# A change to a kernel

A Trainium2 kernel in Tile. Each change is traced through the code before it is run; then its result is given, and at the end why.

## The inputs

From the reference program:

~~~python
kernel_name = 'mk_gnn_preln_d4_gnn_r16_a962d7'
~~~

The reference program's inputs, by name, type and shape:

~~~text
x: float32 [6250, 128]
src: int32 [100000]
dst: int32 [100000]
edge_attr_3: float32 [100000, 3]
L0_gnn_W1: float32 [128, 128]
L0_gnn_b1: float32 [128]
L0_gnn_W2: float32 [128, 128]
L0_gnn_b2: float32 [128]
L2_gnn_W: float32 [128, 128]
L2_gnn_b: float32 [128]
L3_gnn_W1: float32 [131, 128]
L3_gnn_b1: float32 [128]
L3_gnn_W2: float32 [128, 128]
L3_gnn_b2: float32 [128]
L3_gnn_gamma: float32 [128]
L3_gnn_beta: float32 [128]
~~~

## The kernel

This version passes the check below. Parts that the changes do not touch are left out, as marked.

~~~python
from contextlib import ExitStack
import concourse.bass as bass
import concourse.tile as tile
from concourse import mybir
from concourse.masks import make_identity
F32 = mybir.dt.float32
F16 = mybir.dt.float16
I32 = mybir.dt.int32
AF = mybir.ActivationFunctionType
ALU = mybir.AluOpType
AX = mybir.AxisListType
PSUM = bass.MemoryType.PSUM
DRAM = bass.MemoryType.DRAM
P = 128
N = 6250
E = 100000
NC = 49
NP = NC * P
NT = 784
NTR = 782
GT = 16
NG = NT // GT
PAD = 48
GW = 224
CAPS = 8
# ... lines 26 to 31 stand in the diff
LNMAX = 11.5
TSC = 1024.0
WN = 5
SB = 250
SBW = SB // WN
NW = N // WN
DENSE = (4250, 4750, 4750)
XA = max(DENSE)
class Gnn:
    def __init__(self, ctx, tc, io):
        self.ctx, self.tc, self.nc, self.io = ctx, tc, tc.nc, io
# ... lines 43 to 49 stand in the diff
        nc.scalar.dma_start(self.srcT, io["srcT"])
        def row(name):
            t = cp.tile([P, P], F32, name=name)
            nc.scalar.dma_start(t, io[name].to_broadcast([P, P]))
            return t
        def mat(name, ap, k=P):
            t = cp.tile([k, P], F32, name=name)
            nc.scalar.dma_start(t, ap)
            return t
        self.eps = cp.tile([P, 1], F32, name="eps")
        nc.gpsimd.memset(self.eps, EPS)
        self.ones = cp.tile([P, P], F32, name="ones")
        nc.gpsimd.memset(self.ones, 1.0)
        self.ident = cp.tile([P, P], F32, name="ident")
        make_identity(nc, self.ident)
        self.ident16 = cp.tile([P, P], F16, name="ident16")
        nc.vector.tensor_copy(self.ident16, self.ident)
        ci = tmp.tile([P, 256], I32, name="ci")
        nc.gpsimd.iota(ci, pattern=[[1, 256]], base=0, channel_multiplier=0)
        self.iota = cp.tile([P, 256], F32, name="iota")
        nc.vector.tensor_copy(self.iota, ci)
        self.iota16 = cp.tile([P, 256], F16, name="iota16")
        nc.vector.tensor_copy(self.iota16, ci)
        pi = cp.tile([P, 1], I32, name="pi")
        nc.gpsimd.iota(pi, pattern=[[1, 1]], base=0, channel_multiplier=1)
        self.iotap = cp.tile([P, 1], F32, name="iotap")
        nc.vector.tensor_copy(self.iotap, pi)
        self.zrow = cp.tile([P, GW], F16, name="zrow")
        nc.gpsimd.memset(self.zrow, 0.0)
        base = tmp.tile([P, NT], I32, name="base")
        nc.gpsimd.iota(base, pattern=[[32, NT // 4], [0, 4]], base=-PAD, channel_multiplier=0)
        self.dl = cp.tile([P, NT], F32, name="dl")
# ... lines 82 to 93 left out
        for k, (sh, least) in enumerate(((1, 0), (P, WN))):
            f1 = tmp.tile([ST, FQ], I32, name="f1")
            nc.sync.dma_start(f1, flat[sh:sh + E].rearrange("(p q) -> p q", q=FQ))
            nc.gpsimd.memset(bad[:, 1 + k:2 + k], 0.0)
            df = tmp.tile([ST, FQ], F32, name="df")
            nc.vector.tensor_sub(df, f1, f0)
            nc.vector.tensor_reduce(bad[:ST, 1 + k:2 + k], df, axis=AX.X, op=ALU.min)
            nc.vector.tensor_scalar(bad[:ST, 1 + k:2 + k], bad[:ST, 1 + k:2 + k], least - 0.5, None, op0=ALU.is_lt)
        nc.vector.tensor_reduce(bad[:, 3:4], bad[:, 0:3], axis=AX.X, op=ALU.add)
        pf = self.psn.tile([P, P], F32, name="pn")
        nc.tensor.matmul(pf[0:1, 0:1], bad[:, 3:4], self.ones[:, 0:1], start=True, stop=True)
        self.flag = cp.tile([1, 1], I32, name="flag")
        nc.vector.tensor_copy(self.flag, pf[0:1, 0:1])
        self.w01, self.b01 = mat("w01", io["w01"]), row("b01")
        self.w02, self.b02 = mat("w02", io["w02"]), row("b02")
        self.w2, self.b2 = mat("w2", io["w2"]), row("b2")
        self.w31a, self.w31b = mat("w31a", io["w31"][:P, :]), mat("w31b", io["w31"][P:P + 3, :], 3)
        self.b31 = row("b31")
        self.w32, self.b32 = mat("w32", io["w32"]), row("b32")
        self.gam, self.bet = row("gam"), row("bet")
        self.deg = cp.tile([P, NC], F32, name="deg")
        self.dinv = cp.tile([P, NC], F32, name="dinv")
# ... lines 116 to 121 stand in the diff
        self.nc.sync.dma_start(x, self.xd[k][c * P:(c + 1) * P, :])
        return x
    def store_x(self, k, c, x):
        self.nc.scalar.dma_start(self.xd[k][c * P:(c + 1) * P, :], x)
    def layernorm(self, out, x):
        nc, nd = self.nc, self.nd
        st = nd.tile([P, 6], F32, name="st")
        nc.vector.bn_stats(st, x)
        mv = nd.tile([P, 2], F32, name="mv")
        nc.vector.bn_aggr(mv, st)
        sd = nd.tile([P, 1], F32, name="sd")
        nc.scalar.activation(sd, mv[:, 1:2], AF.Sqrt, bias=self.eps)
# ... lines 134 to 143 stand in the diff
        nc.scalar.activation(sq, v, AF.Square)
        ss = nd.tile([P, CAPS], F32, name="ss")
        nc.vector.tensor_reduce(ss, sq.rearrange("p (c d) -> p c d", d=DC), axis=AX.X, op=ALU.add)
        nr = nd.tile([P, CAPS], F32, name="nr")
        nc.scalar.activation(nr, ss, AF.Sqrt)
        nc.vector.tensor_scalar(nr, nr, 1e-12, 1.0 / sc, op0=ALU.max, op1=ALU.mult)
        rn = nd.tile([P, CAPS], F32, name="rn")
        nc.vector.reciprocal(rn, nr)
        nc.vector.tensor_mul(out.rearrange("p (c d) -> p c d", d=DC),
                             v.rearrange("p (c d) -> p c d", d=DC),
                             rn.unsqueeze(2).to_broadcast([P, CAPS, DC]))
    def store(self, k, c, t):
        self.nc.sync.dma_start(self.tab[k][c * P:(c + 1) * P, :], t)
    def put(self, k, c, v):
        if not self.split:
# ... lines 159 to 165 stand in the diff
    def degrees(self):
        nc, cp = self.nc, self.cp
        sd = cp.tile([P, NC], F32, name="dsq")
        nc.scalar.activation(sd, self.deg, AF.Sqrt, bias=self.ones[:, 0:1])
        nc.vector.reciprocal(self.dinv, sd)
        nc.vector.tensor_scalar(self.isz, self.deg, 0.5, None, op0=ALU.is_lt)
        dm = cp.tile([P, NC], F32, name="dm")
        nc.vector.tensor_scalar(dm, self.deg, 1.0, None, op0=ALU.max)
        nc.vector.reciprocal(self.rdeg, dm)
        if not self.split:
            self.d_up0 = self.d_dn0 = self.d_up1 = self.d_dn1 = self.dinv
            self.rd_dn = self.rdeg
            return
        def times(name, t, k):
            o = cp.tile([P, NC], F32, name=name)
            nc.vector.tensor_scalar(o, t, k, None, op0=ALU.mult)
            return o
        self.d_up0, self.d_dn0 = times("d_up0", self.dinv, TSC), times("d_dn0", self.dinv, 1.0 / TSC)
        self.rd_dn = times("rd_dn", self.rdeg, 1.0 / TSC)
        aw, ab = self.nd.tile([P, P], F32, name="sq"), self.nd.tile([P, P], F32, name="lny")
        nc.scalar.activation(aw, self.w01, AF.Abs)
        nc.scalar.activation(ab, self.b01, AF.Abs)
        pw = self.psn.tile([P, P], F32, name="pn")
        nc.tensor.matmul(pw, self.ones, aw, start=True, stop=True)
        nc.vector.scalar_tensor_tensor(ab, pw, LNMAX, ab, op0=ALU.mult, op1=ALU.add)
        m = self.nd.tile([P, 1], F32, name="sd")
        nc.vector.tensor_reduce(m, ab, axis=AX.X, op=ALU.max)
        nc.vector.tensor_scalar(m, m, 1e-30, 2.0 ** -15, op0=ALU.max, op1=ALU.mult)
        r = self.nd.tile([P, 1], F32, name="rs")
        nc.vector.reciprocal(r, m)
        up, dn = cp.tile([P, 1], I32, name="sc_up"), cp.tile([P, 1], I32, name="sc_dn")
# ... lines 197 to 202 stand in the diff
        self.put(0, c, v)
    def fin_gcn1(self, c, aT):
        nc, nd = self.nc, self.nd
        pn = self.psn.tile([P, P], F32, name="pn")
        nc.tensor.matmul(pn, aT, self.w01, start=True, stop=True)
        y = nd.tile([P, P], F32, name="y")
        nc.vector.scalar_tensor_tensor(y, pn, self.d_dn0[:, c:c + 1], self.b01, op0=ALU.mult, op1=ALU.add)
        v = nd.tile([P, P], F32, name="v")
        nc.scalar.mul(v, y, self.d_up1[:, c:c + 1])
        self.put(1, c, v)
    def fin_gcn2(self, c, aT):
        nc, nd = self.nc, self.nd
        x = self.load_x(0, c)
        pn = self.psn.tile([P, P], F32, name="pn")
        nc.tensor.matmul(pn, aT, self.w02, start=True, stop=True)
        y = nd.tile([P, P], F32, name="y")
        nc.vector.scalar_tensor_tensor(y, pn, self.d_dn1[:, c:c + 1], self.b02, op0=ALU.mult, op1=ALU.add)
        nc.vector.tensor_add(x, x, y)
        self.store_x(1, c, x)
        h = nd.tile([P, P], F32, name="hh")
        self.ln_relu(h, x)
        xc = nd.tile([P, P], F32, name="xc") if self.split else self.h[c]
# ... lines 225 to 241 stand in the diff
        pn = self.psn.tile([P, P], F32, name="pn")
        nc.tensor.matmul(pn, aT, self.w2, start=True, stop=True)
        y = nd.tile([P, P], F32, name="y")
# ... lines 245 to 253 stand in the diff
        nc.tensor.matmul(pg, hT, self.w31a, start=True, stop=True)
        gt = nd.tile([P, P], F32, name="gt")
        nc.vector.tensor_add(gt, pg, self.b31)
        self.store(4, c, gt)
    def fin_mlp(self, c, aT):
        nc, nd = self.nc, self.nd
        x = self.load_x(3, c)
# ... lines 261 to 267 stand in the diff
        self.layernorm(z, y)
        nc.vector.tensor_mul(z, z, self.gam)
        nc.vector.tensor_add(z, z, self.bet)
        o = nd.tile([P, P], F32, name="o")
        nc.vector.tensor_add(o, z, x)
        nc.scalar.dma_start(self.io["out"][c * P:(c + 1) * P, :], o)
    def fast(self):
# ... lines 275 to 297 stand in the diff
        nc = self.nc
        HW = 14
        lo = dp.tile([P, NT], I32, name="lo")
        nc.vector.tensor_single_scalar(lo, self.dstT, 15, op=ALU.bitwise_and)
        hi = dp.tile([P, NT], I32, name="hi")
        nc.vector.tensor_single_scalar(hi, self.dstT, 4, op=ALU.logical_shift_right)
        lof, hif = dp.tile([P, NT], F16, name="lof"), dp.tile([P, NT], F16, name="hif")
        nc.vector.tensor_copy(lof, lo)
        hb = dp.tile([P, NT], I32, name="hb")
        nc.gpsimd.iota(hb, pattern=[[8, NG], [0, GT]], base=-3, channel_multiplier=0)
        nc.vector.tensor_sub(hif, hi, hb)
        sel = dp.tile([16, 240], F32, name="sel")
        nc.gpsimd.memset(sel, 0.0)
        nc.gpsimd.affine_select(out=sel, in_=sel, pattern=[[-1, 240]], compare_op=ALU.not_equal,
                                fill=1.0, base=112, channel_multiplier=1)
        zero = dp.tile([P, 512], F16, name="zero")
        nc.vector.memset(zero, 0.0)
        pd = psd.tile([P, 512], F32, name="pd")
        nc.tensor.matmul(pd[:16, :], zero[:, :16], zero, start=True, stop=False, skip_group_check=True)
        B = 112
        for t0 in range(0, NT, B):
            ol = dp.tile([P, B, 16], F16, name="ol", bufs=2)
            nc.vector.tensor_tensor(ol, lof[:, t0:t0 + B].unsqueeze(2).to_broadcast([P, B, 16]),
                                    self.iota16[:, :16].unsqueeze(1).to_broadcast([P, B, 16]), op=ALU.is_equal)
            oh = dp.tile([P, B, HW], F16, name="ohh", bufs=2)
            nc.vector.tensor_tensor(oh, hif[:, t0:t0 + B].unsqueeze(2).to_broadcast([P, B, HW]),
                                    self.iota16[:, :HW].unsqueeze(1).to_broadcast([P, B, HW]), op=ALU.is_equal)
            for j in range(B):
                g = (t0 + j) // GT
                nc.tensor.matmul(pd[:16, 8 * g:8 * g + HW], ol[:, j, :], oh[:, j, :], start=False,
                                 stop=(t0 + j == NT - 1), skip_group_check=True)
        ds_ = dp.tile([16, 8 * NC], F32, name="ds")
        nc.vector.tensor_copy(ds_, pd[:16, 3:3 + 8 * NC])
        d3 = ds_.rearrange("l (c j) -> l c j", j=8)
        pn = self.psn.tile([P, P], F32, name="pn")
        for j in range(8):
            nc.tensor.matmul(pn[:, :NC], sel[:, 112 - 16 * j:240 - 16 * j], d3[:, :, j],
                             start=(j == 0), stop=(j == 7))
        nc.vector.tensor_copy(self.deg, pn[:, :NC])
        self.degrees()
        QW = NW // ST
        pt = self.psn.tile([P, P], F32, name="pn")
        nc.tensor.transpose(pt[:NC, :], self.deg, self.ident)
        dT = dp.tile([NC, P], F32, name="dT")
        nc.vector.tensor_copy(dT, pt[:NC, :])
        dd = self.dr.tile([NC, P], F32, name="degd")
        nc.sync.dma_start(dd, dT)
        dw = dp.tile([ST, QW, WN], F32, name="dw")
        nc.sync.dma_start(dw.rearrange("p k d -> p (k d)"),
                          dd.rearrange("a b -> (a b)")[0:N].rearrange("(p k) -> p k", p=ST))
        cw = dp.tile([ST, QW], F32, name="cw")
        nc.vector.tensor_reduce(cw, dw, axis=AX.X, op=ALU.add)
        cs = dp.tile([ST, QW + 1], F32, name="cs")
# ... lines 351 to 353 left out
        before = dp.tile([ST, ST], F32, name="bef")
# ... lines 355 to 357 left out
        pb = self.psn.tile([P, P], F32, name="pn")
        nc.tensor.matmul(pb[:ST, 0:1], before, cs[:, QW:QW + 1], start=True, stop=True)
        of = dp.tile([ST, QW], F32, name="of")
        nc.vector.tensor_scalar(of, cs[:, :QW], pb[:ST, 0:1], None, op0=ALU.add)
        self.woff = self.cp.tile([ST, QW], I32, name="woff")
        nc.vector.tensor_copy(self.woff, of)
    def window_columns(self, wp):
# ... lines 365 to 372 left out
        for k in range(QW):
# ... lines 374 to 379 left out
            nc.vector.tensor_scalar(out, d, WN - 0.5, 1000.0, op0=ALU.is_gt, op1=ALU.mult)
# ... lines 381 to 384 left out
            nc.vector.scalar_tensor_tensor(cc, hi, float(WN), d, op0=ALU.mult, op1=ALU.add)
# ... lines 386 to 389 left out
            for v, o in ((cc, self.wcc), (lf, self.wlo)):
                pt = self.psn.tile([P, P], F32, name="pn")
                nc.tensor.transpose(pt[:, :ST], v, self.ident[:ST, :ST])
                nc.scalar.copy(o[:, :, k], pt[:, :ST])
    def windows_and_sum(self):
        with self.tc.tile_pool(name="win", bufs=1) as wp, \
                self.tc.tile_pool(name="psw", bufs=2, space=PSUM) as self.psw, \
                self.tc.tile_pool(name="woh", bufs=6) as self.wop:
            self.window_columns(wp)
            self.fast_sum(0, DENSE[0], self.fin_gcn1, make=True)
    def count_block(self, pool, b):
        nc = self.nc
        a = pool.tile([P, NC, SB], F16, name="a")
        CW = NC * WN
        for j in range(0, SBW, 2):
            pw = self.psw.tile([P, 2, NC, WN], F32, name="pw")
            for i in range(2):
                w = b * SBW + j + i
                q, k = divmod(w, NW // ST)
                ol = self.wop.tile([P, P], F16, name="wol")
                nc.vector.tensor_scalar(ol, self.iota16[:, :P], self.wlo[:, q, k:k + 1], None, op0=ALU.is_equal)
                oc = self.wop.tile([P, CW], F16, name="woc")
                nc.vector.tensor_scalar(oc, self.iota16[:, :CW], self.wcc[:, q, k:k + 1], None, op0=ALU.is_equal)
                nc.tensor.matmul(pw[:, i, :, :].rearrange("p h d -> p (h d)"), ol, oc, start=True, stop=True)
            dst = a[:, :, WN * j:WN * (j + 2)].rearrange("p h (i d) -> p h i d", d=WN)
            nc.scalar.copy(dst, pw.rearrange("p i h d -> p h i d"))
        nc.sync.dma_start(self.amat[b], a.rearrange("p h d -> p (h d)"))
        return a
    def gather(self, out, table, t):
        self.nc.gpsimd.indirect_dma_start(
            out=out, out_offset=None, in_=table,
            in_offset=bass.IndirectOffsetOnAxis(ap=self.srcT[:, t:t + 1], axis=0))
    def onehot(self, pool, t, dt=F32):
        oh = pool.tile([P, P], dt, name="oh")
        self.nc.vector.tensor_scalar(oh, (self.iota if dt == F32 else self.iota16)[:, :P], self.dl[:, t:t + 1],
                                     None, op0=ALU.is_equal)
        return oh
    def open_group(self):
        pg = self.psg.tile([P, GW], F32, name="pg")
        self.nc.tensor.matmul(pg, self.zrow[:, :P], self.zrow[:, :GW], start=True, stop=False, skip_group_check=True)
        return pg
    def scatter(self, pg, j, msg, oh, last=False):
        o = 32 * (j // 4)
        self.nc.tensor.matmul(pg[:, o:o + P], msg, oh, start=False, stop=last, skip_group_check=True)
    def fast_sum(self, k, X, fin, make=False):
        nc, tc = self.nc, self.tc
        with tc.tile_pool(name="acc", bufs=1) as ap, tc.tile_pool(name="amat", bufs=2) as mp, \
                tc.tile_pool(name="rows", bufs=16) as rp, tc.tile_pool(name="oh", bufs=8) as op, \
                tc.tile_pool(name="psa", bufs=2, space=PSUM) as psa, \
                tc.tile_pool(name="psg", bufs=2, space=PSUM) as self.psg:
            acc = ap.tile([P, NP], F32, name="acc")
            state = {"dense": 0, "rest": X, "done": 0}
            def advance():
                while state["done"] < NC:
                    c = state["done"]
                    s, e = c * P, (c + 1) * P
                    if (e > X or e <= state["dense"]) and (e <= X or e <= state["rest"]) and \
                            (s >= X or min(e, X) <= state["dense"]):
                        fin(c, acc[:, s:e])
# ... lines 449 to 451 left out
            def own(ps, c, s, e):
                z = self.zp[c]
                if k == 3:
                    z = rp.tile([P, 2, P], F16, name="own", bufs=3)
                    nc.vector.tensor_scalar(z, self.zp[c], self.isz[:, c:c + 1], None, op0=ALU.mult)
                for i in range(2):
                    nc.tensor.matmul(ps, z[:, i, :], self.ident16[:, s:e], start=False, stop=(i == 1), skip_group_check=True)
            def dense(b):
                if make:
                    a = self.count_block(mp, b)
                else:
                    a = mp.tile([P, NC, SB], F16, name="a")
# ... lines 464 to 466 left out
                ps = psa.tile([P, SB], F32, name="ps")
                for h in range(NC):
                    for i in range(2):
                        nc.tensor.matmul(ps, self.zp[h][:, i, :], a[:, h, :], start=(h == 0 and i == 0), stop=False,
                                         skip_group_check=True)
                n = b * SB
                while n < (b + 1) * SB:
                    c = n // P
                    e = min((c + 1) * P, (b + 1) * SB)
                    own(ps[:, n - b * SB:e - b * SB], c, n - c * P, e - c * P)
                    n = e
                nc.scalar.copy(acc[:, b * SB:(b + 1) * SB], ps)
                state["dense"] = (b + 1) * SB
            def gathered():
                upto = X
                for g in range(max(0, (X - 177) // P), NG):
                    if P * g + 176 <= X:
                        continue
                    pg = self.open_group()
                    for j in range(GT):
                        t = g * GT + j
                        if t >= NTR or 32 * (t // 4) + 80 <= X:
                            continue
                        r = rp.tile([P, 2, P], F16, name="r")
                        self.gather(r.rearrange("p a b -> p (a b)"), self.tabs[k], t)
                        oh = self.onehot(op, t, F16)
                        self.scatter(pg, j, r[:, 0, :], oh)
                        self.scatter(pg, j, r[:, 1, :], oh)
                        yield
                    own(pg[:, PAD:PAD + P], g, 0, P)
                    e = min(P * g + 176, NP)
                    o = P * g - PAD
                    s = max(o, X)
                    if s < upto:
                        nc.vector.tensor_add(acc[:, s:upto], acc[:, s:upto], pg[:, s - o:upto - o])
                    nc.scalar.copy(acc[:, upto:e], pg[:, upto - o:e - o])
                    upto = e
                    state["rest"] = NP if g == NG - 1 else P * g + 80
# ... lines 505 to 509 left out
            for b in range(nb):
                while fed < per * (b + 0.5):
# ... lines 512 to 518 left out
    def fast_mlp(self):
        nc, tc = self.nc, self.tc
        with tc.tile_pool(name="acc", bufs=3) as self.ap, tc.tile_pool(name="rows", bufs=4) as rp, \
                tc.tile_pool(name="oh", bufs=8) as op, tc.tile_pool(name="pse", bufs=3, space=PSUM) as pse, \
                tc.tile_pool(name="psg", bufs=3, space=PSUM) as self.psg:
            st = {"name": 0}
            for g in range(NG):
                pg = self.open_group()
                at = rp.tile([3, GT * P], F32, name="at", bufs=3)
                nc.sync.dma_start(at, self.io["attrT"][:, g * GT * P:(g + 1) * GT * P])
                for q in range(GT // 4):
                    r = rp.tile([P, 4, P], F32, name="r4")
                    pe = pse.tile([P, 4, P], F32, name="pe")
                    n = min(4, NTR - g * GT - q * 4)
                    for i in range(n):
                        j = q * 4 + i
                        self.gather(r[:, i, :], self.tab[4], g * GT + j)
                        nc.tensor.matmul(pe[:, i, :], at[:, j * P:(j + 1) * P], self.w31b, start=True, stop=True)
                    s = rp.tile([P, 4, P], F32, name="s4")
                    nc.vector.tensor_add(s[:, :n, :], r[:, :n, :], pe[:, :n, :])
                    m = rp.tile([P, 4, P], F32, name="m4")
                    nc.scalar.activation(m[:, :n, :], s[:, :n, :], AF.Gelu)
                    for i in range(n):
                        j = q * 4 + i
                        self.scatter(pg, j, m[:, i, :], self.onehot(op, g * GT + j), last=(j == GT - 1 or g * GT + j == NTR - 1))
                self.collect(g, pg, st, self.fin_mlp)
    def collect(self, g, pg, st, fin):
        nc, k = self.nc, st["name"]
        a = self.ap.tile([P, P + 48], F32, name=f"a{k}", bufs=3)
        nc.scalar.copy(a, pg[:, PAD:GW])
        if g > 0:
            b = st["acc"]
            nc.vector.tensor_add(b[:, 80:128], b[:, 80:128], pg[:, 0:48])
            nc.vector.tensor_add(a[:, 0:48], a[:, 0:48], b[:, 128:176])
            fin(g - 1, b[:, :P])
        st["acc"] = a
        if g == NG - 1:
            fin(g, a[:, :P])
    def fast_route(self):
        nc, tc = self.nc, self.tc
        UR = PAD + NP + 2 * P
        with ExitStack() as ctx:
            dloc = self.dr.tile([P, NT], F16, name="dloc")
            with tc.tile_pool(name="flat", bufs=1) as fp:
                fl = fp.tile([P, NT], I32, name="fl")
                nc.sync.dma_start(fl, self.io["dstE"].rearrange("a b -> (a b)")[0:NT * P].rearrange("(p q) -> p q", p=P))
                fb = fp.tile([P, NT], I32, name="fb")
                nc.gpsimd.iota(fb, pattern=[[1, NT]], base=0, channel_multiplier=NT)
                nc.vector.tensor_single_scalar(fb, fb, 9, op=ALU.logical_shift_right)
                ff = fp.tile([P, NT], F32, name="ff")
                nc.vector.tensor_scalar(ff, fb, -32.0, float(PAD), op0=ALU.mult, op1=ALU.add)
                fh = fp.tile([P, NT], F16, name="fh")
                nc.vector.tensor_add(fh, ff, fl)
# ... lines 572 to 578 stand in the diff
            self.psg = ctx.enter_context(tc.tile_pool(name="psg", bufs=2, space=PSUM))
            uts = [self.dr.tile([UR, 2 * P], F16, name=f"ut{s}") for s in range(3)]
            zpad = rp.tile([P, 2 * P], F16, name="zpad", bufs=1)
            nc.vector.memset(zpad, 0.0)
            for ut in uts:
                nc.sync.dma_start(ut[0:PAD, :], zpad[:PAD, :])
                for k in range(2):
                    nc.sync.dma_start(ut[PAD + NP + k * P:PAD + NP + (k + 1) * P, :], zpad)
            def put_u(s, c, us):
                b = rp.tile([P, 2, P], F16, name="ub")
                nc.scalar.copy(b[:, 0, :], us)
# ... lines 590 to 598 stand in the diff
            def fin(s, c, aT):
                pn = self.psn.tile([P, P], F32, name="pn")
                nc.tensor.transpose(pn, aT, self.ident)
                u = rp.tile([P, P], F32, name="us")
                if s < 2:
                    self.capnorm(u, pn, USC)
                    put_u(s + 1, c, u)
# ... lines 606 to 626 stand in the diff
                    nc.sync.dma_start(uw.rearrange("p a b -> p (a b)"), uts[s][r0:r0 + P, :])
# ... lines 628 to 672 stand in the diff
                tc.tile_pool(name="sps", bufs=2, space=PSUM) as ps:
            agg = self.dr.tile([NP + P, P], F32, name="agg")
            utab = self.dr.tile([NP, P], F32, name="utab")
            zero = s1.tile([P, P], F32, name="szero")
            nc.vector.memset(zero, 0.0)
            ti = s1.tile([P, 1], I32, name="sti")
            nc.gpsimd.iota(ti, pattern=[[1, 1]], base=TRASH, channel_multiplier=1)
            trash = s1.tile([P, 1], F32, name="strash")
            nc.vector.tensor_copy(trash, ti)
            low = s1.tile([ST, ST], F32, name="slow")
            nc.gpsimd.memset(low, 1.0)
            nc.gpsimd.affine_select(out=low, in_=low, pattern=[[-1, ST]], compare_op=ALU.is_gt,
                                    fill=0.0, base=0, channel_multiplier=1)
            def edges(make):
                nc.sync.dma_start(agg.rearrange("(k p) d -> p k d", p=P),
                                  zero.unsqueeze(1).to_broadcast([P, NC + 1, P]))
                with tc.For_i(0, E // ST, 1) as t:
                    si = sp.tile([ST, 1], I32, name="si")
                    nc.sync.dma_start(si, self.io["srcE"][bass.ds(t * ST, ST), :])
# ... lines 692 to 694 left out
                    nc.scalar.dma_start(dr_, self.io["dstE"][bass.ds(t * ST, ST), :].rearrange("a b -> b a").to_broadcast([ST, ST]))
# ... lines 696 to 701 left out
                    nc.vector.tensor_scalar(same, drf, df, None, op0=ALU.is_equal)
                    pm = ps.tile([P, P], F32, name="pm")
# ... lines 704 to 706 left out
                    before = sp.tile([ST, ST], F32, name="before")
                    nc.vector.tensor_mul(before, same, low)
                    cnt = sp.tile([ST, 1], F32, name="cnt")
                    nc.vector.tensor_reduce(cnt, before, axis=AX.X, op=ALU.add)
                    nc.vector.tensor_scalar(cnt, cnt, 0.5, None, op0=ALU.is_lt)
                    ix = sp.tile([ST, 1], F32, name="ixf")
                    nc.vector.tensor_sub(ix, df, trash[:ST])
                    nc.vector.tensor_mul(ix, ix, cnt)
                    nc.vector.tensor_add(ix, ix, trash[:ST])
                    ii = sp.tile([ST, 1], I32, name="ixi")
                    nc.vector.tensor_copy(ii, ix)
                    nc.gpsimd.indirect_dma_start(out=agg, out_offset=bass.IndirectOffsetOnAxis(ap=ii[:, 0:1], axis=0),
                                                 in_=xs, in_offset=None, compute_op=ALU.add)
            def rows(table, ix, name):
                r = sp.tile([ST, P], F32, name=name)
                nc.gpsimd.indirect_dma_start(out=r, out_offset=None, in_=table,
                                             in_offset=bass.IndirectOffsetOnAxis(ap=ix[:, 0:1], axis=0))
                return r
            def chunk(c, own=None):
                a = sp.tile([P, P], F32, name="sa")
                nc.sync.dma_start(a, agg[c * P:(c + 1) * P, :])
                pt = ps.tile([P, P], F32, name="pm")
                nc.tensor.matmul(pt, a, self.ident, start=True, stop=own is None)
                if own is not None:
                    nc.tensor.matmul(pt, own, self.ident, start=False, stop=True)
# ... lines 732 to 737 stand in the diff
                nc.sync.dma_start(a, agg[c * P:(c + 1) * P, :])
                nc.vector.tensor_copy(self.deg[:, c:c + 1], a[:, 0:1])
            self.degrees()
            for c in range(NC):
                self.prep0(c)
            for k, fin in ((0, self.fin_gcn1), (1, self.fin_gcn2)):
                edges(lambda t, si, di: rows(self.tab[k], si, "sr"))
                for c in range(NC):
                    own = sp.tile([P, P], F32, name="sown")
                    nc.sync.dma_start(own, self.tab[k][c * P:(c + 1) * P, :])
                    fin(c, chunk(c, own))
            for c in range(NC):
                nc.sync.dma_start(utab[c * P:(c + 1) * P, :], self.h[c])
            def route(t, si, di):
                z = rows(self.tab[2], si, "sr")
                u = rows(utab, di, "sru")
                pr = sp.tile([ST, P], F32, name="spr")
                nc.vector.tensor_mul(pr, z, u)
                lg = sp.tile([ST, CAPS], F32, name="slg")
                nc.vector.tensor_reduce(lg, pr.rearrange("p (c d) -> p c d", d=DC), axis=AX.X, op=ALU.add)
                nc.scalar.activation(lg, lg, AF.Exp)
                sm = sp.tile([ST, 1], F32, name="ssm")
                nc.vector.tensor_reduce(sm, lg, axis=AX.X, op=ALU.add)
                nc.vector.reciprocal(sm, sm)
                nc.vector.tensor_scalar(lg, lg, sm, None, op0=ALU.mult)
                ms = sp.tile([ST, P], F32, name="sms")
                nc.vector.tensor_mul(ms.rearrange("p (c d) -> p c d", d=DC), z.rearrange("p (c d) -> p c d", d=DC),
                                     lg.unsqueeze(2).to_broadcast([ST, CAPS, DC]))
                return ms
            for it in range(3):
                edges(route)
                for c in range(NC):
# ... lines 770 to 778 left out
            edges(lambda t, si, di: rows(self.tab[3], si, "sr"))
            for c in range(NC):
                own = sp.tile([P, P], F32, name="sown")
                nc.vector.tensor_scalar(own, self.h[c], self.isz[:, c:c + 1], None, op0=ALU.mult)
                self.fin_mean(c, chunk(c, own))
            def mlp(t, si, di):
                r = rows(self.tab[4], si, "sr")
                at = sp.tile([3, ST], F32, name="sat")
                nc.sync.dma_start(at, self.io["attrT"][:, bass.ds(t * ST, ST)])
                pe = ps.tile([P, P], F32, name="pm")
                nc.tensor.matmul(pe[:ST, :], at, self.w31b, start=True, stop=True)
                s = sp.tile([ST, P], F32, name="ss_")
                nc.vector.tensor_add(s, r, pe[:ST, :])
                m = sp.tile([ST, P], F32, name="sm_")
                nc.scalar.activation(m, s, AF.Gelu)
                return m
            edges(mlp)
            for c in range(NC):
                self.fin_mlp(c, chunk(c))
    def build(self):
# ... lines 799 to 811 stand in the diff
            self.fast()
        with br.Else():
            self.split = False
            self.slow()
def build_gnn(tc, io):
    with ExitStack() as ctx:
        Gnn(ctx, tc, io).build()
def layout(np, inputs):
    L = NT * P
    x = np.zeros((NP, P), np.float32)
    x[:N] = inputs["x"]
    src = np.zeros((L + P,), np.int32)
    src[:E] = inputs["src"]
    dst = np.full((L + P,), NP - 1, np.int32)
    dst[:E] = inputs["dst"]
    attr = np.zeros((3, L), np.float32)
    attr[:, :E] = np.asarray(inputs["edge_attr_3"]).T
    def row(k):
        return np.ascontiguousarray(np.asarray(inputs[k]).reshape(1, P))
# ... lines 831 to 847 left out
def kernel(**inputs):
# ... lines 849 to 851 left out
    arrays = {f"in_{k}": v for k, v in layout(np, inputs).items()}
    nc = bacc.Bacc("TRN2", target_bir_lowering=False, num_devices=1)
    io = {k[3:]: nc.dram_tensor(k, v.shape, mybir.dt.from_np(v.dtype), kind="ExternalInput").ap()
          for k, v in arrays.items()}
    io["out"] = nc.dram_tensor("out_0", (NP, P), F32, kind="ExternalOutput").ap()
# ... lines 857 to 860 left out
~~~

## The check

Each version is built for the chip and then run in the instruction-level simulator with its race detector on. The run must end, and the outputs must be finite and agree with the reference within bounds. A version can fail by a data race, a semaphore race, a deadlock, NaN or inf, wrong values, a read of memory that it has not written, or a refusal by the build. The simulator fills memory that was never written with NaN and refuses most reads of bytes that still belong to an earlier tile. Tile gives a tile its slot at its first write; tiles of one tag take their slots in the order in which the code first writes them, while other ready work may be reordered; a deadlock over slots is found when the kernel is built. The race detector takes semaphore waits and drains, with what follows from them, as order. Queue order serves between TensorE's matmuls and transposes, except in the row-tile case below; on another engine it does not order a compute instruction's write after an earlier compute instruction's read, whatever the distance. It also counts as data races, when nothing orders them, two engines on one PSUM bank and 32-partition quadrant, reads included; two matmuls from different row tiles of one tiling mode into one bank and quadrant; and two Pool instructions in which different Q7 cores both read or both write the same 16 partitions, the cores being counted from each operand's start partition. A wait on an engine's compute instruction covers its earlier compute instructions. Most reads of SBUF or PSUM bytes last written under another tensor's name are refused, padding included.

## Change 1, to the kernel above

~~~diff
--- before.py
+++ after.py
@@ -26,6 +26,7 @@
 DC = 16
 LAG = 3
 USC = 256.0
+POOLQ = (1, 3)
 ST = 125
 TRASH = NP
 EPS = 1e-5
@@ -43,7 +44,6 @@
     def setup(self):
         nc, io, tmp = self.nc, self.io, self.tmp
         cp, dr = self.cp, self.dr
-        self.h = [cp.tile([P, P], F32, name=f"h{c}") for c in range(NC)]
         self.dstT = cp.tile([P, NT], I32, name="dstT")
         nc.sync.dma_start(self.dstT, io["dstT"])
         self.srcT = cp.tile([P, NT], I32, name="srcT")
@@ -116,6 +116,7 @@
         self.rdeg = cp.tile([P, NC], F32, name="rdeg")
         self.isz = cp.tile([P, NC], F32, name="isz")
         self.tab = [dr.tile([NP, P], F32, name=f"tab{k}") for k in range(5)]
+        self.h3 = dr.tile([NP, P], F32, name="h3")
         self.xd = [io["x"]] + [dr.tile([NP, P], F32, name=f"xd{k}") for k in range(1, 4)]
     def load_x(self, k, c):
         x = self.nd.tile([P, P], F32, name="x", bufs=6)
@@ -134,10 +135,10 @@
         rs = nd.tile([P, 1], F32, name="rs")
         nc.vector.reciprocal(rs, sd)
         nc.vector.tensor_scalar(out, x, mv[:, 0:1], rs, op0=ALU.subtract, op1=ALU.mult)
-    def ln_relu(self, out, x):
+    def ln_relu(self, out, x, sc=1.0):
         y = self.nd.tile([P, P], F32, name="lny")
         self.layernorm(y, x)
-        self.nc.scalar.activation(out, y, AF.Relu)
+        self.nc.scalar.activation(out, y, AF.Relu, scale=sc)
     def capnorm(self, out, v, sc=1.0):
         nc, nd = self.nc, self.nd
         sq = nd.tile([P, P], F32, name="sq")
@@ -159,7 +160,7 @@
             self.store(k, c, v)
             return
         nc = self.nc
-        z = self.zput[c]
+        z = self.nd.tile([P, 2, P], F16, name="z2") if self.zput is None else self.zput[c]
         nc.scalar.copy(z[:, 0, :], v)
         nc.vector.tensor_sub(z[:, 1, :], v, z[:, 0, :])
         nc.sync.dma_start(self.tabs[k][c * P:(c + 1) * P, :], z.rearrange("p a b -> p (a b)"))
@@ -197,6 +198,9 @@
         nc.vector.tensor_single_scalar(up, r.bitcast(I32), 0x7F800000, op=ALU.bitwise_and)
         nc.vector.tensor_scalar(dn, up, -1.0, float(0x7F000000), op0=ALU.mult, op1=ALU.add)
         self.d_up1, self.d_dn1 = times("d_up1", self.dinv, up.bitcast(F32)), times("d_dn1", self.dinv, dn.bitcast(F32))
+    def first_h(self):
+        for c in range(NC):
+            self.ln_relu(self.h[c], self.load_x(0, c))
     def prep0(self, c):
         v = self.nd.tile([P, P], F32, name="v")
         self.nc.vector.tensor_scalar(v, self.h[c], self.d_up0[:, c:c + 1], None, op0=ALU.mult)
@@ -225,17 +229,13 @@
         self.capnorm(xc, h)
         self.store(2, c, xc)
     def fin_route(self, c, u):
-        nc = self.nc
+        nc, nd = self.nc, self.nd
         x = self.load_x(1, c)
         nc.vector.tensor_add(x, x, u)
         self.store_x(2, c, x)
-        self.ln_relu(self.h[c], x)
-        if not self.split:
-            self.store(3, c, self.h[c])
-    def prep3(self, c):
-        v = self.nd.tile([P, P], F32, name="v")
-        self.nc.scalar.mul(v, self.h[c], TSC)
-        self.put(3, c, v)
+        h = nd.tile([P, P], F32, name="hh") if self.split else self.h[c]
+        self.ln_relu(h, x, TSC if self.split else 1.0)
+        self.put(3, c, h)
     def fin_mean(self, c, aT):
         nc, nd = self.nc, self.nd
         x = self.load_x(2, c)
@@ -245,9 +245,11 @@
         nc.vector.scalar_tensor_tensor(y, pn, self.rd_dn[:, c:c + 1], self.b2, op0=ALU.mult, op1=ALU.add)
         nc.vector.scalar_tensor_tensor(x, y, 0.0, x, op0=ALU.max, op1=ALU.add)
         self.store_x(3, c, x)
-        self.ln_relu(self.h[c], x)
+        h = nd.tile([P, P], F32, name="hh")
+        self.ln_relu(h, x)
+        nc.scalar.dma_start(self.h3[c * P:(c + 1) * P, :], h)
         pt = self.psn.tile([P, P], F32, name="pn")
-        nc.tensor.transpose(pt, self.h[c], self.ident)
+        nc.tensor.transpose(pt, h, self.ident)
         hT = nd.tile([P, P], F32, name="hT")
         nc.scalar.copy(hT, pt)
         pg = self.psn.tile([P, P], F32, name="pn")
@@ -261,7 +263,9 @@
         pn = self.psn.tile([P, P], F32, name="pn")
         nc.tensor.matmul(pn, aT, self.w32, start=True, stop=True)
         s = nd.tile([P, P], F32, name="s")
-        nc.vector.tensor_add(s, pn, self.h[c])
+        h = nd.tile([P, P], F32, name="h3", bufs=3)
+        nc.sync.dma_start(h, self.h3[c * P:(c + 1) * P, :])
+        nc.vector.tensor_add(s, pn, h)
         y = nd.tile([P, P], F32, name="y")
         nc.vector.scalar_tensor_tensor(y, self.b32, self.deg[:, c:c + 1], s, op0=ALU.mult, op1=ALU.add)
         z = nd.tile([P, P], F32, name="z")
@@ -275,23 +279,26 @@
         tc, dr = self.tc, self.dr
         self.tabs = {k: dr.tile([NP, 2 * P], F16, name=f"tabs{k}") for k in (0, 1, 3)}
         self.amat = [dr.tile([P, NC * SB], F16, name=f"amat{b}") for b in range(XA // SB)]
-        with tc.tile_pool(name="deg", bufs=1) as dp, tc.tile_pool(name="psd", bufs=1, space=PSUM) as psd:
-            self.fast_degrees(dp, psd)
         with tc.tile_pool(name="zparts", bufs=1) as zp:
+            self.h = [zp.tile([P, P], F32, name=f"h{c}") for c in range(NC)]
             za = [zp.tile([P, 2, P], F16, name=f"za{c}") for c in range(NC)]
             zb = [h.bitcast(F16).rearrange("p (a b) -> p a b", a=2) for h in self.h]
             self.zput = za
+            with tc.tile_pool(name="deg", bufs=1) as dp, tc.tile_pool(name="psd", bufs=1, space=PSUM) as psd:
+                self.first_h()
+                self.fast_degrees(dp, psd)
             for c in range(NC):
                 self.prep0(c)
             self.zp, self.zput = za, zb
             self.windows_and_sum()
             self.zp = zb
             self.fast_sum(1, DENSE[1], self.fin_gcn2)
+        self.zput = None
         self.fast_route()
         with tc.tile_pool(name="zparts", bufs=1) as zp:
-            self.zp = self.zput = [zp.tile([P, 2, P], F16, name=f"zp{c}") for c in range(NC)]
+            self.zp = [zp.tile([P, 2, P], F16, name=f"zp{c}") for c in range(NC)]
             for c in range(NC):
-                self.prep3(c)
+                self.nc.sync.dma_start(self.zp[c].rearrange("p a b -> p (a b)"), self.tabs[3][c * P:(c + 1) * P, :])
             self.fast_sum(3, DENSE[2], self.fin_mean)
         self.fast_mlp()
     def fast_degrees(self, dp, psd):
@@ -572,7 +579,7 @@
                 nc.sync.dma_start(dloc, fh)
             dflat = dloc.rearrange("a b -> (a b)").unsqueeze(0)
             self.ap = ctx.enter_context(tc.tile_pool(name="acc", bufs=3))
-            zp = ctx.enter_context(tc.tile_pool(name="z", bufs=2 * LAG + 2))
+            zp = ctx.enter_context(tc.tile_pool(name="z", bufs=2 * LAG + 3))
             rp = ctx.enter_context(tc.tile_pool(name="ro", bufs=3))
             pse = ctx.enter_context(tc.tile_pool(name="pse", bufs=3, space=PSUM))
             pst = ctx.enter_context(tc.tile_pool(name="pst", bufs=1, space=PSUM))
@@ -590,9 +597,10 @@
                 nc.vector.tensor_sub(b[:, 1, :], us, b[:, 0, :])
                 nc.scalar.dma_start(uts[s][PAD + c * P:PAD + (c + 1) * P, :], b.rearrange("p a b -> p (a b)"))
             for c in range(NC):
-                nc.sync.dma_start(self.h[c], self.tab[2][c * P:(c + 1) * P, :])
+                xc = rp.tile([P, P], F32, name="xc")
+                nc.sync.dma_start(xc, self.tab[2][c * P:(c + 1) * P, :])
                 us = rp.tile([P, P], F32, name="us")
-                nc.vector.tensor_scalar(us, self.h[c], USC, None, op0=ALU.mult)
+                nc.vector.tensor_scalar(us, xc, USC, None, op0=ALU.mult)
                 put_u(0, c, us)
             zs, ohs = {}, {}
             sts = [{"name": s} for s in range(3)]
@@ -606,21 +614,20 @@
                 else:
                     self.capnorm(u, pn)
                     self.fin_route(c, u)
-            def stage(s, g):
-                if s == 0:
-                    z = zp.tile([P, GT, P], F32, name="z")
-                    ot = zp.tile([P, GT * P], F16, name="ot")
-                    for j in range(GT):
-                        self.gather(z[:, j, :], self.tab[2], g * GT + j)
-                    for q in range(GT // 4):
-                        o = (g * GT + q * 4) * P
-                        db = rp.tile([P, 4 * P], F16, name="db", bufs=4)
-                        nc.sync.dma_start(db, dflat[:, o:o + 4 * P].to_broadcast([P, 4 * P]))
-                        nc.vector.tensor_scalar(ot[:, q * 4 * P:(q + 1) * 4 * P], db, self.iotap, None, op0=ALU.is_equal)
-                    zs[g], ohs[g] = z, ot
+            def load(g):
+                z = zp.tile([P, GT, P], F32, name="z")
+                ot = zp.tile([P, GT * P], F16, name="ot")
+                for j in range(GT):
+                    self.gather(z[:, j, :], self.tab[2], g * GT + j)
+                for q in range(GT // 4):
+                    o = (g * GT + q * 4) * P
+                    db = rp.tile([P, 4 * P], F16, name="db", bufs=4)
+                    nc.sync.dma_start(db, dflat[:, o:o + 4 * P].to_broadcast([P, 4 * P]))
+                    nc.vector.tensor_scalar(ot[:, q * 4 * P:(q + 1) * 4 * P], db, self.iotap, None, op0=ALU.is_equal)
+                zs[g], ohs[g] = z, ot
+            def weights(s, g):
                 z, ot = zs[g], ohs[g]
                 lg = rp.tile([P, GT, CAPS], F32, name="lg")
-                ohq = []
                 for q in range(GT // 4):
                     uw = rp.tile([P, 2, P], F16, name="uw", bufs=6)
                     r0 = 128 * g + 32 * q
@@ -628,45 +635,82 @@
                     pe = pse.tile([P, 4, P], F32, name="pe")
                     for i in range(4):
                         j = q * 4 + i
-                        nc.tensor.matmul(pe[:, i, :], ot[:, j * P:(j + 1) * P], uw[:, 0, :], start=True, stop=False)
-                        nc.tensor.matmul(pe[:, i, :], ot[:, j * P:(j + 1) * P], uw[:, 1, :], start=False, stop=True)
-                    pt = pst.tile([P, 4, P], F16, name="pt")
-                    for i in range(4):
-                        j = q * 4 + i
-                        nc.tensor.transpose(pt[:, i, :], ot[:, j * P:(j + 1) * P], self.ident16)
-                    oq = rp.tile([P, 4, P], F32, name="oq", bufs=5)
-                    nc.scalar.copy(oq, pt)
-                    ohq.append(oq)
+                        for k in range(2):
+                            nc.tensor.matmul(pe[:, i, :], ot[:, j * P:(j + 1) * P], uw[:, k, :], start=(k == 0), stop=(k == 1))
                     pr = rp.tile([P, 4, P], F32, name="pr")
                     nc.vector.tensor_mul(pr, z[:, q * 4:q * 4 + 4, :], pe)
                     nc.vector.tensor_reduce(lg[:, q * 4:q * 4 + 4, :].rearrange("p j c -> p (j c)"),
                                             pr.rearrange("p j (c d) -> p (j c) d", d=DC), axis=AX.X, op=ALU.add)
                 ex = rp.tile([P, GT, CAPS], F32, name="ex")
                 nc.scalar.activation(ex, lg, AF.Exp, scale=1.0 / USC)
+                return ex
+            def softmax(ex):
                 sm = rp.tile([P, GT], F32, name="sm")
                 nc.vector.tensor_reduce(sm, ex, axis=AX.X, op=ALU.add)
                 nc.vector.reciprocal(sm, sm)
                 pw = rp.tile([P, GT, CAPS], F32, name="pw")
                 nc.vector.tensor_mul(pw, ex, sm.unsqueeze(2).to_broadcast([P, GT, CAPS]))
+                return pw
+            def messages(s, g, pw):
+                z, ot = zs[g], ohs[g]
                 pg = self.open_group()
                 for q in range(GT // 4):
-                    ms = rp.tile([P, 4, P], F32, name="ms", bufs=3)
-                    eng = nc.gpsimd if q == 3 else nc.vector
+                    if q % 2 == 0:
+                        pt = pst.tile([P, 8, P], F16, name="pt")
+                        for i in range(8):
+                            j = q * 4 + i
+                            nc.tensor.transpose(pt[:, i, :], ot[:, j * P:(j + 1) * P], self.ident16)
+                        oq = rp.tile([P, 8, P], F32, name="oq", bufs=3)
+                        nc.scalar.copy(oq, pt)
+                    ms = rp.tile([P, 4, P], F32, name="ms", bufs=4)
+                    eng = nc.gpsimd if q in POOLQ else nc.vector
                     eng.tensor_mul(ms.rearrange("p j (c d) -> p (j c) d", d=DC),
                                    z[:, q * 4:q * 4 + 4, :].rearrange("p j (c d) -> p (j c) d", d=DC),
                                    pw[:, q * 4:q * 4 + 4, :].rearrange("p j c -> p (j c)").unsqueeze(2)
                                    .to_broadcast([P, 4 * CAPS, DC]))
                     for i in range(4):
-                        self.scatter(pg, q * 4 + i, ms[:, i, :], ohq[q][:, i, :])
-                nc.tensor.matmul(pg[:, PAD:PAD + P], self.h[g], self.ident, start=False, stop=True, skip_group_check=True)
-                self.collect(g, pg, sts[s], lambda c, a: fin(s, c, a))
+                        self.scatter(pg, q * 4 + i, ms[:, i, :], oq[:, q % 2 * 4 + i, :])
+                xc = rp.tile([P, P], F32, name="xc")
+                nc.sync.dma_start(xc, self.tab[2][g * P:(g + 1) * P, :])
+                nc.tensor.matmul(pg[:, PAD:PAD + P], xc, self.ident, start=False, stop=True, skip_group_check=True)
                 if s == 2:
                     del zs[g], ohs[g]
-            for step in range(NG + 2 * LAG):
-                for s in range(3):
-                    g = step - s * LAG
-                    if 0 <= g < NG:
-                        stage(s, g)
+                return pg
+            items = [(s, step - s * LAG) for step in range(NG + 2 * LAG) for s in range(3) if 0 <= step - s * LAG < NG]
+            load(0)
+            wait_b, wait_c, made = [], [], set()
+            def run_b():
+                s, g, pw = wait_b.pop(0)
+                return s, g, messages(s, g, pw)
+            def run_c():
+                s, c, a = wait_c.pop(0)
+                fin(s, c, a)
+                made.add((s, c))
+            def gather_up(s, g, pg):
+                self.collect(g, pg, sts[s], lambda c, a: wait_c.append((s, c, a)))
+            for n in range(len(items) + 2):
+                ex = b = None
+                if n < len(items):
+                    s, g = items[n]
+                    need = (s - 1, min(g + 1, NC - 1))
+                    while s and need not in made:
+                        if wait_c:
+                            run_c()
+                        else:
+                            gather_up(*run_b())
+                    if s == 0 and g + 1 < NG:
+                        load(g + 1)
+                    ex = weights(s, g)
+                if wait_b:
+                    b = run_b()
+                if ex is not None:
+                    wait_b.append((s, g, softmax(ex)))
+                while wait_c:
+                    run_c()
+                if b:
+                    gather_up(*b)
+            while wait_c:
+                run_c()
     def slow(self):
         nc, tc = self.nc, self.tc
         with tc.tile_pool(name="sl", bufs=2) as sp, tc.tile_pool(name="sl1", bufs=1) as s1, \
@@ -732,6 +776,8 @@
                 aT = sp.tile([P, P], F32, name="saT")
                 nc.vector.tensor_copy(aT, pt)
                 return aT
+            self.h = [s1.tile([P, P], F32, name=f"sh{c}") for c in range(NC)]
+            self.first_h()
             edges(lambda t, si, di: self.ones[:ST, :])
             for c in range(NC):
                 a = sp.tile([P, P], F32, name="sa")
@@ -799,13 +845,10 @@
         nc, tc, ctx = self.nc, self.tc, self.ctx
         self.cp = ctx.enter_context(tc.tile_pool(name="const", bufs=1))
         self.dr = ctx.enter_context(tc.tile_pool(name="dram", bufs=1, space=DRAM))
-        self.nd = ctx.enter_context(tc.tile_pool(name="node", bufs=3))
+        self.nd = ctx.enter_context(tc.tile_pool(name="node", bufs=2))
         self.psn = ctx.enter_context(tc.tile_pool(name="psn", bufs=2, space=PSUM))
         with tc.tile_pool(name="tmp", bufs=1) as self.tmp:
             self.setup()
-        for c in range(NC):
-            x = self.load_x(0, c)
-            self.ln_relu(self.h[c], x)
         rv = nc.values_load(self.flag[0:1, 0:1], min_val=0, max_val=4 * P)
         with tc.If(rv < 1) as br:
             self.split = True
~~~

### Trace

1. The hunks, in order.
 - `POOLQ = (1, 3)`: which message quarters run on Pool.
 - `setup`: the 49 `h` tiles leave `const`. A DRAM tile `self.h3` is added.
 - `ln_relu`: a `scale` argument.
 - `put`: takes a `z2` tile from `nd` when `self.zput is None`.
 - `first_h`: a new helper that replaces the loop in `build`.
 - `fin_route`: `hh` in the split path, `put(3, ...)`. `prep3` is gone.
 - `fin_mean` and `fin_mlp`: `h` travels through DRAM `h3`.
 - `fast`: `h` in `zparts`, `deg` nested inside, `zput = None`, `zp` loaded from `tabs[3]`.
 - Route pools: `z` bufs 8 to 9, new tag `xc`, `oq` and `pt` hold 8 blocks, `ms` bufs 4. The stage is split into `load`, `weights`, `softmax`, `messages`, plus a driver loop.
 - `slow`: `sh{c}` tiles in `sl1`. `build`: `node` bufs 3 to 2.

2. Space in the route phase, as a difference from the passing version. `h` gives back 49*512 = 25088 B. `z` and `ot` add one slot each: 8192 + 4096 = 12288. `xc` adds 3*512 = 1536. `oq` goes from 5*2048 to 3*4096, +2048. `ms` adds 2048. `nd` gains `h3` (3*512) and `z2` (2*512), 2560, and loses one slot of at least `lny, sq, v, y, hh, xc, hT, gt, s, z, o`, 5632. Net: -25088 + 12288 + 1536 + 2048 + 2048 + 2560 - 5632 = -10240 B. The route phase shrinks.

3. The other phases. Windows plus first sum hold `h` and `za` as before. The deg phase now adds `za`, 25088 B, to a pool whose large tags include `lo, hi, hb` (3136 each), `lof, hif` (1568 each), `ol` 7168 and `ohh` 6272. Together with both 25088 B sets this is far below the windows phase, which has `acc` 25088 and `amat` 49000. `slow` swaps one `h` set for `sh`. Space closes.

4. PSUM in the route: `psn` 2, `pse` 3, `pst` 1, `psg` 2, which is 8 banks. `pt` is now 8*128*2 = 2048 B, exactly one bank, so the count stays 8.

5. Does packing eight transposes in one bank harm anything? Each clears the bank's bits but not data, and nothing in `pt` accumulates (the Trainium skill's PSUM page). Each output is 128 contiguous fp16 at a 256 B multiple, so the paired two-byte writes land whole. The copy to `oq` is a ScalarE read of fp16 from PSUM into fp32 SBUF, which is legal. With one slot, the next `pt` waits for that copy.

6. Indices in `messages`. q=0 fills blocks j 0..7; q=0 uses `oq[:, 0..3]`, q=1 uses 4..7. q=2 fills j 8..15, and q=2, q=3 use 0..3 and 4..7. `ms[:, i, :]` is edge tile q*4+i, matching. `oq` is used by the pair just after its write, so three slots do not block.

7. In `weights`, `start=(k == 0), stop=(k == 1)` per i: i=0 finishes both parts before i=1 clears the bank's bits. The sum is intact.

8. Suspicion: does `z` with nine slots deadlock? Item (0,g) calls `load(g + 1)` before `run_b` of the preceding item (2,g-7). Live then: g-7 up to g+1, nine tiles. The slot wanted is that of g-8, whose last reader, `messages(2, g-8)`, was emitted at item (0,g-1). That is earlier in code order. Example g=10: live 3..11, tile 2 is finished at item (0,9). Nine is enough. At the start, `load(0)` and then `load(1)` use free slots.

9. Is `uw` read before its rows are made? Rows 128g+32q .. +127 in padded coordinates reach at most node 128g+175, chunk g+1. The loop demands `(s - 1, min(g + 1, NC - 1))`. First trip: n=3 is (0,3); it runs messages (0,2), fins (0,0), and collects (0,2), queuing (0,1). n=4 is (1,0): need (0,1), `wait_c` holds it, `run_c` makes it. Item (2,0) needs (1,1): messages (1,2) and its collect run in item (0,6), the fin in item (1,3). Made.

10. The tail. Item (2,45) follows (1,48); its iteration runs messages (1,48) and `collect`, which queues (1,47) and (1,48). Item (2,46) needs (1,47): one `run_c`. Its end flushes (1,48), and (2,47), (2,48) pass. The `else` branch never pops an empty `wait_b`. Two extra trips plus `while wait_c` finish (2,47) and (2,48). All 49 `fin_route` calls occur.

11. Does a delayed `fin` lose its accumulator? `collect(g)` makes `a_g`, finishes `b = a_{g-1}` and queues it. `while wait_c` empties the queue before the next `gather_up`, so at most `a_{g-1}`, `a_g` and the new one are live, three slots per tag `a{k}`. `b[:, :P]` is not changed after being queued. The lambda's `s` is the argument of `gather_up`, so it binds per call.

12. `pg`: made in `run_b`, collected in the same iteration; two slots. `fin` uses `psn`, not `psg`. `pw` is produced after the previous one was consumed; `ex` and `lg` likewise.

13. The self term: `xc` is loaded from `tab[2]` chunk g, the same bytes that `self.h[g]` held before. `tab[2]` was written by `fin_gcn2` for every c. As lhsT with `ident` it gives the transpose into `pg[:, 48:176]`, then the group stops.

14. Pool work: q=1 and q=3 multiply SBUF `z` and `pw` into `ms`, no PSUM operand, all starting at partition 0, so each core keeps its own 16 partitions. The gather into `z` and the PE reads of `ms` are tile dependencies with semaphores.

15. Who writes `tabs[3]` before it is read? `put(3, c, h)` in `fin_route` for all 49 chunks, with `zput = None` set before `fast_route`. `h` is relu(1024*y) = 1024*relu(y), at most about 11.5*1024 = 11776, inside fp16, and the same value `prep3` made. The direct load of `zp[c]` has 256 fp16 per row on both sides, in the order that `put` stored.

16. `h` life in `fast`: `first_h` writes all 49 before `prep0` reads them. `zb` is a view of the same tiles, fully rewritten by `fin_gcn1` before `fast_sum(1)` reads it. After the pool closes the split path no longer touches `self.h`: `fin_gcn2` uses `xc`, `fin_route` uses `hh`, `fin_mean` uses `hh`, `fin_mlp` reads `h3`.

17. `slow`: `self.h` is `sh{c}`, filled by `first_h`. `utab`, `route`'s caller and the `isz` own term read the tiles that `fin_gcn2` and `fin_route` write (`self.h[c]` when not split). `put(3)` stores to `tab[3]`, as before. Lines 770-778 are left out.

18. `nd` at two slots: does any tag need three at once? `fin_mean` uses one `hh`, `y`, `hT`, `gt`; `degrees` one `sq`, `lny`, `sd`, `rs`; `x` keeps six and `h3` has three. Every last use precedes the second next first write of its tag, so there is no cycle. `h3` in DRAM is written per chunk in `fin_mean` and read in `fin_mlp` through a tracked DRAM tile. The string "h3" also names the fourth `zparts` tile and the `nd` tile, but in three different pools; `z` is likewise named in both `node` and the route's `z` pool.

19. Weighing: no fault is found. The riskiest new access is the write of `z` by `load(g + 1)` ahead of `messages(2, g-7)`. It is closed by `bufs=2 * LAG + 3`, with nine live tiles counted. Next is the `uw` read, closed by `while s and need not in made`. The remaining doubt is in left-out lines and the shared name `h3`. The forecast is a pass.

Verdict before the run: it passes the check (chance of passing: 87 in 100).

### Result

The version passed the check.

## Why change 1 passed

A near version produced NaN or inf:

~~~text
NonfiniteError: ut1_17859 has 4096 nan elements, 12.5%
~~~

From that version to this one:

~~~diff
--- before.py
+++ after.py
@@ -679,21 +679,37 @@
             items = [(s, step - s * LAG) for step in range(NG + 2 * LAG) for s in range(3) if 0 <= step - s * LAG < NG]
             load(0)
-            wts, ready = {}, []
+            wait_b, wait_c, made = [], [], set()
+            def run_b():
+                s, g, pw = wait_b.pop(0)
+                return s, g, messages(s, g, pw)
+            def run_c():
+                s, c, a = wait_c.pop(0)
+                fin(s, c, a)
+                made.add((s, c))
+            def gather_up(s, g, pg):
+                self.collect(g, pg, sts[s], lambda c, a: wait_c.append((s, c, a)))
             for n in range(len(items) + 2):
+                ex = b = None
                 if n < len(items):
                     s, g = items[n]
+                    need = (s - 1, min(g + 1, NC - 1))
+                    while s and need not in made:
+                        if wait_c:
+                            run_c()
+                        else:
+                            gather_up(*run_b())
                     if s == 0 and g + 1 < NG:
                         load(g + 1)
                     ex = weights(s, g)
-                if 0 < n <= len(items):
-                    ps, pgi = items[n - 1]
-                    pg = messages(ps, pgi, wts.pop((ps, pgi)))
-                if n < len(items):
-                    wts[s, g] = softmax(ex)
-                for f in ready:
-                    f()
-                ready = []
-                if 0 < n <= len(items):
-                    self.collect(pgi, pg, sts[ps], lambda c, a, q=ps: ready.append(lambda: fin(q, c, a)))
+                if wait_b:
+                    b = run_b()
+                if ex is not None:
+                    wait_b.append((s, g, softmax(ex)))
+                while wait_c:
+                    run_c()
+                if b:
+                    gather_up(*b)
+            while wait_c:
+                run_c()
     def slow(self):
         nc, tc = self.nc, self.tc
~~~

The place most easily broken is the first use of the delayed results. `uw` reads `uts[s][r0:r0 + P, :]` with `r0 = 128 * g + 32 * q`. For g=0 that reaches row 223, which is node 175 after the 48 pad rows, so item (1,0) needs chunks 0 and 1 of `ut1`.

In the near version, n=3 runs fin(0,0), and its collect only appends fin(0,1) to `ready`. At n=4 `weights(1, 0)` is emitted before the `for f in ready` loop, so chunk 1 has no writer yet. For q=2 the read covers rows 64 to 191, and rows 176 to 191 are unwritten. That is 16 rows of 256, or 4096 of 32768 elements, 12.5%, exactly the message.

The rule comes from the check's text and the code: a read emitted before its write has no producer to wait for, and unwritten memory is NaN.

This version sets `need = (s - 1, min(g + 1, NC - 1))`, and `while s and need not in made` runs fin(0,1) before the read. At the tail, (2,46) needs (1,47), which the near version would also leave in `ready` (not run); the same loop covers it. `fin` through `put_u` then writes the rows ahead of the load in code order, so Tile can make the load wait.

On a chip. No chip run of this version is shown, and a pass in the simulator leaves that open.

The trace in hindsight. The forecast was right. Step 9 decided it: it found that (1,0) needs (0,1), still queued after n=3, and that the `need` loop makes it. Step 10 found the same need at (2,46). Step 19 ranked the nine `z` slots above this read, but the near run shows that the `uw` read was the place that really broke. The pass settles, for build and simulator, the doubts over slots and space, the shared name `h3`, and the packed `pt` bank. Step 17 left lines 770-778 unseen. The slow branch is not shown to have run, so its results stay open.

To carry over. When a software pipeline defers the call that writes a DRAM table, trace the first and last trips of every later stage and check that each row its loads cover, overlap into the next chunk included, has its write emitted earlier in the code.
